# A change to a kernel

A Trainium2 kernel in raw Bass. Each change is traced through the code before it is run; then its result is given, and at the end why.

## The inputs

From the reference program:

~~~python
kernel_name = 'mk_xattn_ffn_d2_seqx_r8_2a8dde'
~~~

The reference program's inputs, by name, type and shape:

~~~text
x: float32 [2, 512, 128]
ctx_1024: float32 [2, 154, 128]
mask_BxS2_bk0: bool [2, 154]
L0_xattn_Wq: float32 [128, 128]
L0_xattn_bq: float32 [128]
L0_xattn_Wk: float32 [128, 128]
L0_xattn_bk: float32 [128]
L0_xattn_Wv: float32 [128, 128]
L0_xattn_bv: float32 [128]
L0_xattn_Wo: float32 [128, 128]
L0_xattn_bo: float32 [128]
L0_xattn_gamma: float32 [128]
L0_xattn_beta: float32 [128]
L0_ffn_wf: float32 [128, 128]
L0_ffn_uf: float32 [128, 128]
L0_ffn_bf: float32 [128]
L0_ffn_wi: float32 [128, 128]
L0_ffn_ui: float32 [128, 128]
L0_ffn_bi: float32 [128]
L0_ffn_wc: float32 [128, 128]
L0_ffn_uc: float32 [128, 128]
L0_ffn_bc: float32 [128]
L0_ffn_wo: float32 [128, 128]
L0_ffn_uo: float32 [128, 128]
L0_ffn_bo: float32 [128]
L0_ffn_in_c: float32 [128]
L1_xattn_Wq: float32 [128, 128]
L1_xattn_bq: float32 [128]
L1_xattn_Wkv: float32 [128, 256]
L1_xattn_bkv: float32 [256]
L1_xattn_Wo: float32 [128, 128]
L1_xattn_bo: float32 [128]
L1_ffn_Wg: float32 [128, 8]
L1_ffn_bg: float32 [8]
L1_ffn_W1: float32 [8, 128, 256]
L1_ffn_b1: float32 [8, 256]
L1_ffn_W2: float32 [8, 256, 128]
L1_ffn_b2: float32 [8, 128]
~~~

## The kernel

This version passes the check below. Parts that the changes do not touch are left out, as marked.

~~~python
from contextlib import ExitStack
import concourse.bass as bass
from concourse import mybir
P = 128
NB = 2
NJ = 4
T = NJ * P
TK = 154
KB = 32
TKP = P + KB
KR = TK - P
H = 16
HD = P // H
HG = 4
HQ = H // HG
GW = 32
E = 8
HC = 2
EPS_LN = 1e-5
EPS_DEN = 1e-6
MASKED = -1.75 * 2.0 ** 127
QK_SCALE = float(HD) ** -0.5
QB = HG * HD
ROW_ONE = 3 * QB
ROWS_SCORE = ROW_ONE + 1
NMW = 4 * HG
ROWS_ALL = ROW_ONE + NMW
SEL_K = ((0, ROW_ONE), (2 * QB, ROW_ONE))
SEL_Q = ((4 * QB, ROWS_SCORE), (5 * QB, ROWS_SCORE))
SEL_ON = (0, 1, 4, 6)
SEL_W = 8 * QB + 1
# ... lines 32 to 36 left out
ALU = mybir.AluOpType
ACT = mybir.ActivationFunctionType
AX = mybir.AxisListType
W_FFN = ("wf", "wi", "wc", "uf", "ui", "uc", "wo", "uo")
C_BQ0, C_BF, C_BI, C_BC, C_INC, C_BOF, C_BK1, C_BQ1, C_B1 = 0, 1, 2, 3, 4, 5, 6, 7, 8
N_COLS = C_B1 + E * HC
R_BO0, R_GAMMA, R_BETA, R_BO1, R_BG = 0, P, 2 * P, 3 * P, 4 * P
R_BK0, R_BV0, R_BV1 = R_BG + E, R_BG + E + P, R_BG + E + 2 * P
N_ROWS = R_BV1 + P
LN_X, LN_R, LN_X1, LN_X2, LN_X3 = range(5)
N_LN = 5
NJ_DVE = 2
T_NORM0, T_NORM1, T_NORM2, T_NORM3, T_TURN, T_PROJ, T_IN, T_GATE, T_PICK, T_COMB, T_NEXT = range(11)
UNIT_PE = {1: (0, T_NORM0), 3: (0, T_NORM1), 4: (0, T_NORM2), 5: (0, T_NORM3), 7: (0, T_TURN), 9: (0, T_PROJ),
           11: (1, T_NORM0), 13: (0, T_IN), 15: (0, T_GATE), 17: (0, T_COMB), 18: (1, T_NORM1), 21: (1, T_NORM2)}
UNIT_ACT = {8: (0, T_PROJ), 13: (0, T_IN), 15: (0, T_GATE), 18: (0, T_COMB)}
UNIT_DVE = {1: (0, T_NORM0), 3: (0, T_NORM1), 4: (0, T_NORM2), 5: (0, T_NORM3), 9: (0, T_PROJ), 11: (1, T_NORM0),
            12: (0, T_IN), 15: (0, T_GATE), 16: (0, T_PICK), 18: (1, T_NORM1), 21: (1, T_NORM2)}
TAIL_PE = {(0, 1): T_TURN, (0, 3): T_PROJ, (3, 0): T_IN, (3, 2): T_GATE, (5, 2): T_COMB}
TAIL_ACT = {(0, 1): T_PROJ, (2, 2): T_NEXT, (3, 0): T_IN, (4, 0): T_GATE, (5, 2): T_COMB}
TAIL_DVE = {(0, 3): T_PROJ, (2, 2): T_IN, (3, 3): T_GATE, (4, 2): T_PICK}
LN_X3_UNIT = 10
LAG = 4
def two_blocks(nc, x, ctxt, mask, w_ctx, w_l0, w_ffn, w_l1, cols, rows, w1, w2, b2, out):
    with ExitStack() as ctx:
        def sb(name, shape, dt=F32):
            return ctx.enter_context(nc.sbuf_tensor(name, shape, dt))
        bank = [ctx.enter_context(nc.psum_tensor(f"bank{i}", [P, 512], F32)) for i in range(8)]
        def sem(name):
            return ctx.enter_context(nc.semaphore(name))
# ... lines 67 to 72 left out
        wf_s = sb("wf_s", [P, 8 * P])
        w3_s = sb("w3_s", [P, 2 * P + E])
        col = sb("col", [P, N_COLS])
# ... lines 76 to 88 left out
        ident = sb("ident", [P, P])
# ... lines 90 to 109 left out
        rstd = sb("rstd", [P, N_LN, NB, NJ])
# ... lines 111 to 117 left out
        a_n = sb("a_n", [P, NB, NJ, P])
        y_t = sb("y_t", [P, NB, NJ, P])
        x_beta = sb("x_beta", [P, NB, NJ, P])
# ... lines 121 to 126 left out
        r_t = sb("r_t", [P, NB, NJ, P])
        x1 = sb("x1", [P, NB, NJ, P])
        z_n = a_n
        z_f = q0
        NPR = 2 * (HG + 1)
# ... lines 132 to 136 left out
        cell = y_t[:].rearrange("p b j d -> p b (j d)")
        uo_half = sb("uo_half", [P, P])
        h_f = cell
        x2 = x_t
        x2_bo = x_beta
        s_n = a_n
# ... lines 143 to 145 left out
        NH = 2 * HC
        NEC = 3
# ... lines 148 to 202 left out
        ld_wf = sem("ld_wf")
# ... lines 204 to 207 left out
        b1_ready = sem("b1_ready")
        ld_w2 = sem("ld_w2")
        pool_step = sem("pool_step")
        consts_ready = sem("consts_ready")
        dve_step = sem("dve_step")
        eps_ready = sem("eps_ready")
        r_ready = sem("r_ready")
        bq0_ready = sem("bq0_ready")
        v_pad = sem("v_pad")
        v_ready = sem("v_ready")
        wk_scaled = sem("wk_scaled")
        sel_zero = sem("sel_zero")
        sel_ready = sem("sel_ready")
# ... lines 221 to 236 left out
        rstd_ready = sem("rstd_ready")
# ... lines 238 to 245 left out
        v0_ready = sem("v0_ready")
# ... lines 247 to 249 left out
        gate_c_mm = sem("gate_c_mm")
        gate_c_ready = sem("gate_c_ready")
        a_ready = sem("a_ready")
        a_ready_act = sem("a_ready_act")
        a_tr = sem("a_tr")
        a_f_ready = sem("a_f_ready")
        y_ready = sem("y_ready")
        q0_mm = sem("q0_mm")
        q0_neg = sem("q0_neg")
        q0_exp = sem("q0_exp")
        q0_ready = sem("q0_ready")
        num_mm = sem("num_mm")
        u_ready = sem("u_ready")
        att0_mm = sem("att0_mm")
        x_beta_ready = sem("x_beta_ready")
        z_ready = sem("z_ready")
# ... lines 266 to 270 left out
        cell_ready = sem("cell_ready")
        uo_ready = sem("uo_ready")
        h_mm = sem("h_mm")
        h_act = sem("h_act")
        h_tr = sem("h_tr")
        x2_ready = sem("x2_ready")
        s_ready = sem("s_ready")
# ... lines 278 to 328 left out
        UPB = H + HQ
        UNITS = [(hq, i) for hq in range(HQ) for i in range(HG + 1)]
        UNITS_ALL = NB * UPB
        RING = (0, 1, 6, 7)
        ST = (0, 1, 6)
        PV = 4
        TB = (2, 3)
        XP = ((4, 5), (2, 3))
        K_BANK = (0, 2, 3)
        K_PAIRS = [range(3 * k, min(3 * k + 3, HQ * NB)) for k in range(3)]
        OUT = ((0, slice(0, NJ), XP[0][1]), (1, slice(0, NJ // 2), XP[1][1]), (1, slice(NJ // 2, NJ), XP[0][0]))
        NM = NB * HQ
        SPM = 2 * NJ
        ITEMS = [("turn", 0), ("proj", 0), ("turn", 1), ("proj", 1), ("query", 0), ("query", 1)]
# ... lines 343 to 351 left out
        FIRST = 6
        ALONE = ITEMS.index(("max", 0)) + 6
        PER_UNIT = (3, 2, 2, 2, 2)
        def items_upto(u):
            a, i = divmod(u + 1, HG + 1)
            return min(len(ITEMS), ALONE + a * sum(PER_UNIT) + sum(PER_UNIT[:i]))
        def items_after(u):
            return range(items_upto(u - 1) if u >= 0 else 0, items_upto(u))
        for m in range(NM):
            assert ITEMS.index(("max", m)) < items_upto(m * (HG + 1) - 2 if m else -1)
        ITEM_BANK, BEFORE, LAST = [], [], {}
# ... lines 363 to 367 left out
        def item_bank(kind, m):
            return bank[ITEM_BANK[ITEMS.index((kind, m))]]
        def spread_bank(n):
            return XP[1][1] if n < 2 or n >= E else XP[0][1]
        LN_ORDER = [(LN_X, 0), (LN_X, 1), (LN_R, 0), (LN_X1, 0), (LN_R, 1), (LN_X1, 1), (LN_X2, 0), (LN_X2, 1),
                    (LN_X3, 0), (LN_X3, 1)]
        def ln_count(n, b):
            return LN_ORDER.index((n, b)) + 1
        def pv_done(u):
            return u // (HG + 1) * 2 + (2 if u % (HG + 1) == HG else 1)
# ... lines 378 to 401 left out
        def _(pool):
            steps = [0]
            def link(ins):
                steps[0] += 1
                ins.then_inc(pool_step, 1)
                pool.wait_ge(pool_step, steps[0])
# ... lines 408 to 414 left out
            def rstd_of(n, b):
                k = ln_count(n, b)
                pool.wait_ge(var_ready, k)
                pool.tensor_tensor(rstd[:, n, b], vare[:, n, b], m_half[:], ALU.pow).then_inc(rstd_ready, 1)
                pool.wait_ge(rstd_ready, k)
                pool.wait_ge(mean_ready, k)
                pool.tensor_tensor(mean_rstd[:, n, b], neg_mean[:, n, b], rstd[:, n, b], ALU.mult)\
                    .then_inc(mean_rstd_ready, 1)
            def weight_lo(k):
                pool.wait_ge(w_hi, k + 1)
                w, h, lo = (w2_s, w2_h, w2_l) if k < 4 else (w1_s, w1_h, w1_l)
                s = slice(2 * (k % 4), 2 * (k % 4) + 2)
                pool.tensor_tensor(lo[:, s], w[:, s], h[:, s].bitcast(F32), ALU.subtract).then_inc(w_lo, 1)
            def add_rows(dst, src, off, b, done):
                v = row[:, off:off + P].rearrange("p (o d) -> p o d", o=1).broadcast_to([P, NJ, P])
                pool.tensor_tensor(dst[:, b], src[:, b], v, ALU.add).then_inc(done, 1)
# ... lines 431 to 475 left out
            pool.wait_ge(v_ready, 1)
            pool.wait_ge(cell_ready, 1)
            weight_lo(0)
            weight_lo(1)
            pool.wait_ge(cell_ready, 2)
            weight_lo(2)
            for b in range(NB):
# ... lines 483 to 489 left out
            def scaled_lo(n):
                pool.wait_ge(ec_hi, n + 1)
                pool.tensor_tensor(ec_l[:, n % NEC], ec[:, n % NEC], ec_h[:, n % NEC].bitcast(F32),
                                   ALU.subtract).then_inc(ec_lo, 1)
            def one_row(b):
                pool.wait_ge(logit_mm, b + 1)
                pool.memset(e_f[0:1, b], 1.0).then_inc(e_one, 1)
# ... lines 497 to 507 left out
        def _(act):
            act.dma_start(ctx_t[:, :, 0:TK], ctxt).then_inc(ld_ctx, 16)
            act.dma_start(wc_s[:], w_ctx).then_inc(ld_ctx, 16)
            act.dma_start(col[:], cols).then_inc(ld_col, 16)
            act.dma_start(mask_u[:, :, 0:TK], mask).then_inc(ld_mask, 16)
            def copy_out(src, dst, ready, n, done):
                act.wait_ge(ready, n)
                nc.scalar.activation(dst, src, ACT.Copy).then_inc(done, 1)
            def weight_hi(k):
                act.wait_ge(ld_w2 if k < 4 else ld_b1, 16)
                w, h = (w2_s, w2_h) if k < 4 else (w1_s, w1_h)
                s = slice(2 * (k % 4), 2 * (k % 4) + 2)
                nc.scalar.activation(h[:, s], w[:, s], ACT.Copy).then_inc(w_hi, 1)
            def values_out(b):
                act.wait_ge(v0_ready, b + 1)
                nc.scalar.activation(v1[:, b, 0], bank[b][:, 2 * P:3 * P], ACT.Copy)
                nc.scalar.activation(v1[:, b, 1], bank[2 + b][:, 2 * P:3 * P], ACT.Copy).then_inc(v1_ready, 1)
            def normalise(n, b, src, dst, ready, first=NJ_DVE):
                act.wait_ge(mean_rstd_ready, ln_count(n, b))
                for j in range(first, NJ):
                    last = nc.scalar.activation(dst[:, b, j], src(b, j), ACT.Identity,
                                                bias=mean_rstd[:, n, b, j:j + 1], scale=rstd[:, n, b, j:j + 1])
                last.then_inc(ready, 1)
            def key_exp(b):
                act.wait_ge(k0_neg, b + 1)
                nc.scalar.activation(k0_e[:, b], k0_m[:, b], ACT.Exp).then_inc(k0_exp, 1)
            def query_exp(b):
                act.wait_ge(q0_mm, b + 1)
                if b == 0:
                    act.wait_ge(bq0_ready, 1)
                nc.scalar.activation(q_m[:, b], bank[6 + b][:], ACT.Relu, bias=bq0_neg[:], scale=-1.0)\
                  .then_inc(q0_neg, 1)
                act.wait_ge(q0_neg, b + 1)
                nc.scalar.activation(q_e[:, b], q_m[:, b], ACT.Exp, scale=-1.0).then_inc(q0_exp, 1)
            def denominator(b):
                act.wait_ge(kv0_ready, b + 1)
                act.wait_ge(q0_ready, b + 1)
                nc.scalar.activation(den[:, b], q0[:, b], ACT.Identity, bias=eps_den[:],
                                     scale=kv0[:, b, P:P + 1]).then_inc(den_ready, 1)
            act.wait_ge(eps_ready, 1)
            nc.scalar.activation(exp_warm[:], eps_den[0:1, :], ACT.Exp)
            act.wait_ge(ld_ctx, 32)
            wk = wc_s[:, 3 * P:4 * P]
            nc.scalar.activation(wk, wk, ACT.Copy, scale=QK_SCALE).then_inc(wk_scaled, 1)
            normalise(LN_X, 0, lambda b, j: x_t[:, b, j], a_n, a_ready_act)
            copy_out(bank[6][:], a_f[:, 0], a_tr, 1, a_f_ready)
# ... lines 554 to 557 left out
            nc.scalar.activation(k_hl[:, 0], bank[5][:, 0:NB * TKP], ACT.Identity, bias=bk1_q[:],
                                 scale=1.0).then_inc(k_hi, 1)
            query_exp(0)
            copy_out(bank[7][:], a_f[:, 1], a_tr, 2, a_f_ready)
# ... lines 562 to 572 left out
            masked = mask_u[:].rearrange("o b (q k) -> o b q k", q=1).broadcast_to([1, NB, HQ, TKP])
            nc.scalar.activation(k_f[ROW_ONE:ROWS_SCORE], masked, ACT.Copy, scale=MASKED).then_inc(kf_ready, 1)
            for k, pairs in enumerate(K_PAIRS):
                n = len(pairs) * TKP
# ... lines 577 to 579 left out
            act.wait_ge(kf_ready, 1 + len(K_PAIRS))
            def keys_of(g):
                own = head_of[0:ROWS_ALL, g:g + 1]
                nc.scalar.activation(kz[0:ROWS_ALL, :, :, g], k_f[0:ROWS_ALL], ACT.Copy, scale=own)\
                  .then_inc(kz_ready, 1)
                nc.scalar.activation(kz_t[0:ROWS_ALL, :, :, g], k_f[0:ROWS_ALL, :, :, P:TKP], ACT.Copy, scale=own)\
                  .then_inc(kz_ready, 1)
            keys_of(0)
            keys_of(1)
            normalise(LN_X1, 0, lambda b, j: x1[:, b, j], z_n, z_ready_act)
            copy_out(bank[6][:], z_f[:, 0], z_tr, 1, z_f_ready)
            act.wait_ge(ld_wf, 16)
            nc.scalar.activation(uo_half[:], wf_s[:, 7 * P:8 * P], ACT.Copy, scale=0.5).then_inc(uo_ready, 1)
            act.wait_ge(r_ready, 2)
            normalise(LN_R, 1, lambda b, j: y_t[:, b, j], y_t, y_ready, 0)
            for step in range(NB):
                bias = gate0 if step == 0 else gate1
                for g in range(3):
                    act.wait_ge(gates_mm, 3 * step + g + 1)
                    nc.scalar.activation(g_act[:, step, g], bank[3 * step + g][:], ACT.Tanh,
                                         bias=bias[:, g:g + 1], scale=1.0 if g == 2 else 0.5).then_inc(gates_act, 1)
                if step == 0:
                    normalise(LN_X1, 1, lambda b, j: x1[:, b, j], z_n, z_ready_act)
                    copy_out(bank[7][:], z_f[:, 1], z_tr, 2, z_f_ready)
                    for k in range(4):
                        weight_hi(k)
            keys_of(2)
            keys_of(3)
            for k in range(4, 8):
                weight_hi(k)
            act.wait_ge(hot_ready, 1)
            nc.scalar.activation(pick_e[:], hot[:].rearrange("p (e o) -> p e o", o=1).broadcast_to([3 * E, E, P]),
                                 ACT.Copy).then_inc(pick_ready, 1)
            for b in range(NB):
                act.wait_ge(h_mm, b + 1)
                nc.scalar.activation(h_f[:, b], bank[b][:], ACT.Tanh, bias=col[:, C_BOF:C_BOF + 1],
                                     scale=1.0).then_inc(h_act, 1)
            def turn_out(b):
                copy_out(item_bank("turn", b)[:], s_f[:, b], s_tr, b + 1, s_f_ready)
            def query_hi(b):
                act.wait_ge(q1_mm, b + 1)
                if b == 1:
                    act.wait_ge(k_mm, len(K_PAIRS))
                nc.scalar.activation(q_hl[b][:, 0], item_bank("proj", b)[:], ACT.Identity, bias=col[:, C_BQ1:C_BQ1 + 1],
                                     scale=1.0).then_inc(q_hi, 1)
            def query_out(m):
                b, q = divmod(m, HQ)
                act.wait_ge(q_mm, m + 1)
                if b == 1:
                    act.wait_ge(kz_ready, 2 * HG)
                nc.scalar.activation(q_s[0:ROWS_SCORE, b, q], item_bank("query", m)[0:ROWS_SCORE], ACT.Identity,
                                     bias=one_row[:], scale=1.0).then_inc(q_ready, 1)
            def max_out(m):
                b, q = divmod(m, HQ)
                src = item_bank("max", m)[ROW_ONE:ROWS_ALL, 0:T // 2].bitcast(BF16)
                copy_out(src, q_s[ROW_ONE:ROWS_ALL, b, q], nm_tr, m + 1, nm_f_ready)
            def item(i):
                kind, m = ITEMS[i]
                if kind == "turn":
                    turn_out(m)
                elif kind == "proj":
                    query_hi(m)
                elif kind == "query":
                    query_out(m)
                elif kind == "max":
                    max_out(m)
            def exps(u):
                act.wait_ge(st_mm, u + 1)
                if u >= NPR:
                    act.wait_ge(pv_mm, pv_done(u - NPR))
                nc.scalar.activation(prob[:, u % NPR], bank[ST[u % 3]][:], ACT.Exp).then_inc(prob_ready, 1)
            def group_out(m):
                b, hq = divmod(m, HQ)
                act.wait_ge(pv_mm, pv_done(b * UPB + hq * (HG + 1) + HG))
                nc.scalar.activation(o_ev[b][hq], bank[PV][:], ACT.Copy).then_inc(o_ev_ready, 1)
# ... lines 655 to 668 left out
            def scaled_hi(n):
                act.wait_ge(ec_ready, n + 1)
                nc.scalar.activation(ec_h[:, n % NEC], ec[:, n % NEC], ACT.Copy).then_inc(ec_hi, 1)
            def hidden(n, c):
                g = n * HC + c
                act.wait_ge(h1_mm, g + 1)
                if g >= NH:
                    act.wait_ge(y_mm, (g - NH) // HC + 1)
                nc.scalar.activation(hid_h[:, g % NH], bank[RING[g % 4]][:], ACT.Relu).then_inc(hid_hi, 1)
# ... lines 678 to 714 left out
        def _(pe):
            def transposes(dst, src, done):
                for j in range(NJ):
                    last = pe.transpose(dst[:, j * P:(j + 1) * P], src[:, j], ident[:])
                last.then_inc(done, 1)
            def context(b, copies):
                if copies:
                    pe.wait_ge(ctx_rep_ready, 1)
                    pe.matmul(bank[2 + b][:, 0:3 * P], ctx_rep[:, b], wc_s[:, 0:3 * P], start=True, stop=True)\
                      .then_inc(ctx_b_mm, 1)
                else:
                    pe.matmul(bank[b][:, 0:3 * P], ctx_t[:, b, 0:P], wc_s[:, 0:3 * P], start=True, stop=True)\
                      .then_inc(ctx_a_mm, 1)
            def turn_a(b):
                pe.wait_ge(a_ready, b + 1)
                pe.wait_ge(a_ready_act, b + 1)
                transposes(bank[6 + b], a_n[:, b], a_tr)
            def queries(b):
                pe.wait_ge(ld_w0, 16)
                pe.wait_ge(a_f_ready, b + 1)
                pe.matmul(bank[6 + b][:], w0_s[:, 0:P], a_f[:, b], start=True, stop=True).then_inc(q0_mm, 1)
            def state(b):
                pe.wait_ge(k0_ready, b + 1)
                pe.wait_ge(v0_ready, b + 1)
                if b == 1:
                    pe.wait_ge(b1_ready, 1)
                    pe.wait_ge(k_lo, 1)
                o = bank[4 + b][:, 0:P + 1]
                pe.matmul(o, k0[:, b, 0], v0[:, b, 0], start=True, stop=False)
                pe.matmul(o, k0[0:KR, b, 1], v0[0:KR, b, 1], start=False, stop=True).then_inc(kv0_mm, 1)
            def bias_rows(b):
                pe.wait_ge(kv0_ready, b + 1)
                pe.wait_ge(ld_row, 16)
                pe.wait_ge(ones_ready, 1)
                bo = row[0:1, R_BO0:R_BO0 + P].rearrange("p (o d) -> p o d", o=1).broadcast_to([1, NJ, P])
                pe.matmul(bank[4 + b][:], ones_r[:], bo, start=True, stop=False)
            def numerator(b):
                pe.wait_ge(kv0_ready, b + 1)
                pe.wait_ge(q0_ready, b + 1)
                pe.matmul(bank[6 + b][:], kv0[:, b, 0:P], q0[:, b], start=True, stop=True).then_inc(num_mm, 1)
            def project(b):
                pe.wait_ge(u_ready, b + 1)
                for j in range(NJ):
                    last = pe.matmul(bank[4 + b][:, j * P:(j + 1) * P], u_f[:, b, j * P:(j + 1) * P],
                                     w0_s[:, P:2 * P], start=False, stop=j == NJ - 1)
                last.then_inc(att0_mm, 1)
            def select(out, windows, q, parts):
                for k, (at, n) in enumerate(windows):
                    mm = pe.matmul(out[0:n], sel[:, q, at:at + n], parts[:, k], start=k == 0, stop=k == 1)
                return mm
            def keys_picked():
                pe.wait_ge(v1_ready, NB)
                pe.wait_ge(sel_ready, len(SEL_ON))
                for k, pairs in enumerate(K_PAIRS):
                    for i in pairs:
                        q, b = divmod(i, NB)
                        c = i % 3 * TKP
                        last = select(bank[K_BANK[k]][:, c:c + TKP], SEL_K, q, k_hl[:, :, b * TKP:b * TKP + TKP])
                    last.then_inc(k_mm, 1)
            def gate_constants():
                pe.wait_ge(ld_wf, 16)
                for g in range(3):
                    last = pe.matmul(bank[1][:, g:g + 1], wf_s[:, (3 + g) * P:(4 + g) * P], col[:, C_INC:C_INC + 1],
                                     start=True, stop=True)
                last.then_inc(gate_c_mm, 1)
            def turn_z(b):
                pe.wait_ge(z_ready, b + 1)
                pe.wait_ge(z_ready_act, b + 1)
                transposes(bank[6 + b], z_n[:, b], z_tr)
# ... lines 784 to 790 left out
            pe.wait_ge(consts_ready, 3)
            pe.transpose(bank[5][0:E * HC, T - P:T], col[:, C_B1:C_B1 + E * HC], ident[:]).then_inc(k1_mm, 1)
            turn_a(0)
            context(1, False)
            queries(0)
            context(1, True)
            turn_a(1)
            state(0)
            queries(1)
            numerator(0)
            bias_rows(0)
            state(1)
            keys_picked()
            project(0)
            numerator(1)
            bias_rows(1)
            gate_constants()
            project(1)
            pe.wait_ge(gate_c_ready, 1)
            turn_z(0)
            pe.wait_ge(kf_ready, 1 + len(K_PAIRS))
            pe.wait_ge(z_f_ready, 1)
            for g in range(3):
                pe.matmul(bank[g][:], wf_s[:, g * P:(g + 1) * P], z_f[:, 0], start=True, stop=True)\
                  .then_inc(gates_mm, 1)
            pe.wait_ge(gates_act, 1)
            pe.matmul(bank[0][:], wf_s[:, 6 * P:7 * P], z_f[:, 0], start=True, stop=False)
            turn_z(1)
            pe.wait_ge(z_f_ready, 2)
            for g in range(3):
                pe.matmul(bank[3 + g][:], wf_s[:, g * P:(g + 1) * P], z_f[:, 1], start=True, stop=False)
            pe.wait_ge(cell_ready, 1)
            for g in range(3):
                pe.matmul(bank[3 + g][:], wf_s[:, (3 + g) * P:(4 + g) * P], cell[:, 0], start=False, stop=True)\
                  .then_inc(gates_mm, 1)
            pe.wait_ge(gates_act, 2)
            pe.matmul(bank[1][:], wf_s[:, 6 * P:7 * P], z_f[:, 1], start=True, stop=False)
            pe.wait_ge(uo_ready, 1)
            pe.wait_ge(cell_ready, 2)
            for b in range(NB):
                pe.matmul(bank[b][:], uo_half[:], cell[:, 1], start=False, stop=True).then_inc(h_mm, 1)
            for b in range(NB):
                pe.wait_ge(h_act, b + 1)
                for j in range(NJ):
                    last = pe.transpose(bank[6 + b][:, j * P:(j + 1) * P], h_f[:, b, j * P:(j + 1) * P], ident[:])
# ... lines 836 to 838 left out
            def turn_in(b):
                pe.wait_ge(s_ready, b + 1)
                pe.wait_ge(s_ready_act, b + 1)
                transposes(item_bank("turn", b), s_n[:, b], s_tr)
            def project_q(b):
                pe.wait_ge(s_f_ready, b + 1)
                pe.matmul(item_bank("proj", b)[:], w3_s[:, 0:P], s_f[:, b], start=True, stop=True).then_inc(q1_mm, 1)
            def query(m):
                b, q = divmod(m, HQ)
                pe.wait_ge(q_lo, b + 1)
                select(item_bank("query", m)[:], SEL_Q, q, q_hl[b]).then_inc(q_mm, 1)
            def scores(n):
                m, i = divmod(n, SPM)
                b, q = divmod(m, HQ)
                j, g = i // 2, i % 2 * 2
                if i == 0:
                    pe.wait_ge(q_ready, m + 1)
                if n == 0:
                    pe.wait_ge(kz_ready, 2 * HG)
                pe.matmul(item_bank("score", n)[:, 0:2 * TK].rearrange("p (g k) -> p g k", k=TK),
                          q_s[0:ROWS_SCORE, b, q, j * P:(j + 1) * P], kz[0:ROWS_SCORE, b, q, g:g + 2, 0:TK],
                          start=True, stop=True).then_inc(score_mm, 1)
            def max_turn(m):
                b, q = divmod(m, HQ)
                pe.wait_ge(nm_parts, m + 1)
                to = item_bank("max", m)[ROW_ONE:ROWS_ALL, 0:T // 2].bitcast(BF16)
                for j in range(NJ):
                    last = pe.transpose(to[:, j * P:(j + 1) * P], nm_part[:, b, q, j], ident_b[:])
                last.then_inc(nm_tr, 1)
            def wait_item(i):
                kind, m = ITEMS[i]
                pe.wait_ge({"turn": s_f_ready, "proj": q_lo, "query": q_ready, "score": max_taken,
                            "max": nm_f_ready}[kind], m + 1)
            def item(i):
                if BEFORE[i] is not None:
                    wait_item(BEFORE[i])
                kind, m = ITEMS[i]
                {"turn": turn_in, "proj": project_q, "query": query, "score": scores, "max": max_turn}[kind](m)
            def st(u):
                b, n = divmod(u, UPB)
                hq, i = UNITS[n]
                pe.wait_ge(nm_f_ready, b * HQ + hq + 1)
                if u >= 3:
                    pe.wait_ge(prob_ready, u - 2)
                stack = kz[0:ROWS_ALL, b, hq, i, 0:P] if i < HG else kz_t[0:ROWS_ALL, b, hq].rearrange("p g k -> p (g k)")
                pe.matmul(bank[ST[u % 3]][:], stack, q_s[0:ROWS_ALL, b, hq], start=True, stop=True).then_inc(st_mm, 1)
            def pv(u):
                b, n = divmod(u, UPB)
# ... lines 887 to 945 left out
            def comb_spread(n):
                b, e = divmod(n, E)
                if e == 0:
                    pe.wait_ge(comb_f_ready, b + 1)
                    pe.wait_ge(pick_ready, 1)
                pe.wait_ge(*((ec_ready, n) if n else (o_normed, HQ + 2)))
                if n == 2:
                    pe.wait_ge(o_ev_ready, NB * HQ)
                pe.matmul(bank[spread_bank(n)][:], pick_e[:, e], comb_f[:, b], start=True, stop=True)\
                  .then_inc(comb_b_mm, 1)
# ... lines 956 to 984 left out
            def y_turn(k):
                b, tiles, to = OUT[k]
                pe.wait_ge(y_f_ready, k + 1)
                for j in range(tiles.start, tiles.stop):
                    last = pe.transpose(bank[to][:, j * P:(j + 1) * P], y_f[:, b, j * P:(j + 1) * P], ident[:])
                last.then_inc(y_tr, 1)
# ... lines 991 to 1021 left out
        def _(dve):
            steps = [0]
            def link(ins):
                steps[0] += 1
                ins.then_inc(dve_step, 1)
                dve.wait_ge(dve_step, steps[0])
            def ln_stats(n, b, src):
                for j in range(NJ):
                    last = dve.bn_stats(stats[:, n, b, j], src[:, j])
                link(last)
                for j in range(NJ):
                    last = dve.bn_aggr(mv[:, n, b, j], stats[:, n, b, j])
                link(last)
                dve.tensor_scalar(vare[:, n, b], mv[:, n, b, :, 1], EPS_LN, None, ALU.add).then_inc(var_ready, 1)
                dve.tensor_scalar(neg_mean[:, n, b], mv[:, n, b, :, 0], -1.0, None, ALU.mult).then_inc(mean_ready, 1)
            def ln_apply(n, b, src, dst, tiles=NJ):
                dve.wait_ge(rstd_ready, ln_count(n, b))
                for j in range(tiles):
                    last = dve.scalar_tensor_tensor(out=dst[:, b, j], in0=src[:, b, j], scalar=mv[:, n, b, j, 0:1],
                                                    in1=rstd[:, n, b, j:j + 1].broadcast_to([P, P]),
                                                    op0=ALU.subtract, op1=ALU.mult)
                return last
            def by_tile(ap):
                return ap.rearrange("p (j d) -> p j d", j=NJ)
            dve.memset(ctx_t[:, :, TK:TKP], 0.0).then_inc(pad_ready, 1)
# ... lines 1047 to 1070 left out
            dve.tensor_scalar(bq0_1[:], col[:, C_BQ0:C_BQ0 + 1], 1.0, None, ALU.add)
            dve.tensor_scalar(bq0_neg[:], col[:, C_BQ0:C_BQ0 + 1], -1.0, None, ALU.mult).then_inc(bq0_ready, 1)
            def keys_values(b):
                dve.wait_ge(ctx_a_mm, b + 1)
                dve.tensor_tensor(k0_b[:, b, 0], bank[b][:, 0:P], row[:, R_BK0:R_BK0 + P], ALU.add)
                dve.wait_ge(ctx_b_mm, b + 1)
                link(dve.tensor_tensor(k0_b[:, b, 1], bank[2 + b][:, 0:P], row[:, R_BK0:R_BK0 + P], ALU.add))
                dve.tensor_scalar(k0_m[:, b], k0_b[:, b], 0.0, None, ALU.min).then_inc(k0_neg, 1)
                dve.tensor_tensor(v0[:, b, 0, 0:P], bank[b][:, P:2 * P], row[:, R_BV0:R_BV0 + P], ALU.add)
                dve.tensor_tensor(v0[:, b, 1, 0:P], bank[2 + b][:, P:2 * P], row[:, R_BV0:R_BV0 + P],
                                  ALU.add).then_inc(v0_ready, 1)
            def keys_phi(b):
                dve.wait_ge(k0_exp, b + 1)
                dve.scalar_tensor_tensor(out=k0[:, b], in0=k0_b[:, b], scalar=1.0, in1=k0_e[:, b],
                                         op0=ALU.add, op1=ALU.max).then_inc(k0_ready, 1)
            def state(b):
                dve.wait_ge(kv0_mm, b + 1)
                dve.tensor_copy(kv0[:, b], bank[4 + b][:, 0:P + 1]).then_inc(kv0_ready, 1)
            def queries_phi(b):
                dve.wait_ge(q0_exp, b + 1)
                dve.scalar_tensor_tensor(out=q0[:, b], in0=bank[6 + b][:], scalar=bq0_1[:], in1=q_e[:, b],
                                         op0=ALU.add, op1=ALU.max).then_inc(q0_ready, 1)
            def reciprocal(b, j0=0, j1=NJ):
                dve.wait_ge(den_ready, b + 1)
                c = slice(j0 * P, j1 * P)
                dve.reciprocal(rden[:, b, c], den[:, b, c]).then_inc(rden_ready, j1 - j0)
            def quotient(b):
                dve.wait_ge(rden_ready, NJ * (b + 1))
                dve.wait_ge(num_mm, b + 1)
                dve.tensor_tensor(u_f[:, b], bank[6 + b][:], rden[:, b], ALU.mult).then_inc(u_ready, 1)
            gamma = row[:, R_GAMMA:R_GAMMA + P].rearrange("p (o d) -> p o d", o=1).broadcast_to([P, NJ, P])
            def residual(b):
                dve.wait_ge(att0_mm, b + 1)
                dve.tensor_tensor(y_t[:, b], by_tile(bank[4 + b][:]), a_n[:, b], ALU.add).then_inc(r_ready, 1)
                dve.wait_ge(r_ready, b + 1)
                ln_stats(LN_R, b, y_t[:, b])
            def centred(b):
                for j in range(NJ):
                    last = dve.scalar_tensor_tensor(out=r_t[:, b, j], in0=y_t[:, b, j],
                                                    scalar=mv[:, LN_R, b, j, 0:1], in1=gamma[:, j],
                                                    op0=ALU.subtract, op1=ALU.mult)
                link(last)
            def first_x1():
                dve.wait_ge(rstd_ready, ln_count(LN_R, 0))
                dve.wait_ge(x_beta_ready, 1)
                for j in range(NJ):
                    last = dve.scalar_tensor_tensor(out=x1[:, 0, j], in0=r_t[:, 0, j],
                                                    scalar=rstd[:, LN_R, 0, j:j + 1], in1=x_beta[:, 0, j],
                                                    op0=ALU.mult, op1=ALU.add)
                link(last)
                ln_stats(LN_X1, 0, x1[:, 0])
            def second_x1():
                dve.wait_ge(y_ready, 1)
                link(dve.tensor_tensor(r_t[:, 1], y_t[:, 1], gamma, ALU.mult))
                dve.wait_ge(x_beta_ready, 2)
                link(dve.tensor_tensor(x1[:, 1], r_t[:, 1], x_beta[:, 1], ALU.add))
                ln_stats(LN_X1, 1, x1[:, 1])
            def gate_constants():
                dve.wait_ge(gate_c_mm, 1)
                dve.tensor_tensor(gate0[:, 2:3], bank[1][:, 2:3], col[:, C_BC:C_BC + 1], ALU.add)
                dve.tensor_scalar(gate0[:, 0:1], bank[1][:, 0:1], col[:, C_BF:C_BF + 1], 0.5, ALU.add, ALU.mult)
                dve.tensor_scalar(gate0[:, 1:2], bank[1][:, 1:2], col[:, C_BI:C_BI + 1], 0.5, ALU.add, ALU.mult)
                dve.tensor_scalar(gate1[:, 0:2], col[:, C_BF:C_BF + 2], 0.5, None, ALU.mult)
                dve.tensor_copy(gate1[:, 2:3], col[:, C_BC:C_BC + 1])
                dve.tensor_scalar(c0_half[:], col[:, C_INC:C_INC + 1], 0.5, None, ALU.mult).then_inc(gate_c_ready, 1)
            def values_pad():
                dve.memset(v_a[:], 0.0)
                link(dve.memset(v_b[:], 0.0))
                dve.memset(v_a[:, :, :, HD:HD + 1], 1.0)
                for g in range(HG):
                    last = dve.memset(v_b[KB * g:KB * g + KB, :, :, GW * g + HD:GW * g + HD + 1], 1.0)
                last.then_inc(v_pad, 1)
            def cell_step(step):
                dve.wait_ge(gates_act, 3 * step + 1)
                if step == 0:
                    dve.tensor_scalar(g_f[:, 0], g_act[:, 0, 0], 1.0, c0_half[:], ALU.add, ALU.mult)
                else:
                    dve.scalar_tensor_tensor(out=g_f[:, 1], in0=g_act[:, 1, 0], scalar=1.0, in1=cell[:, 0],
                                             op0=ALU.add, op1=ALU.mult)
                dve.wait_ge(gates_act, 3 * step + 3)
                link(dve.scalar_tensor_tensor(out=g_i[:, step], in0=g_act[:, step, 1], scalar=1.0,
                                              in1=g_act[:, step, 2], op0=ALU.add, op1=ALU.mult))
                dve.scalar_tensor_tensor(out=cell[:, step], in0=g_i[:, step], scalar=0.5 if step == 0 else 1.0,
                                         in1=g_f[:, step], op0=ALU.mult, op1=ALU.add).then_inc(cell_ready, 1)
                dve.wait_ge(cell_ready, step + 1)
            ln_apply(LN_X, 0, x_t, a_n, NJ_DVE).then_inc(a_ready, 1)
            dve.wait_ge(ld_row_k, 16)
            keys_values(0)
            ln_apply(LN_X, 1, x_t, a_n, NJ_DVE).then_inc(a_ready, 1)
            keys_phi(0)
            queries_phi(0)
            state(0)
            keys_values(1)
            dve.wait_ge(k_hi, 1)
            dve.scalar_tensor_tensor(out=k_hl[:, 1], in0=bank[5][:, 0:NB * TKP], scalar=bk1_q[:],
                                     in1=k_hl[:, 0].bitcast(F32), op0=ALU.add, op1=ALU.subtract).then_inc(k_lo, 1)
            reciprocal(0)
            keys_phi(1)
            quotient(0)
            queries_phi(1)
            state(1)
            reciprocal(1, 0, 4)
            dve.wait_ge(ld_row, 16)
            residual(0)
            centred(0)
            first_x1()
            ln_apply(LN_X1, 0, x1, z_n, NJ_DVE).then_inc(z_ready, 1)
            quotient(1)
            gate_constants()
            residual(1)
            values_pad()
            second_x1()
            cell_step(0)
            ln_apply(LN_X1, 1, x1, z_n, NJ_DVE).then_inc(z_ready, 1)
            cell_step(1)
            for b in range(NB):
                dve.wait_ge(h_tr, b + 1)
                dve.tensor_tensor(x2[:, b], by_tile(bank[6 + b][:]), x1[:, b], ALU.add).then_inc(x2_ready, 1)
                dve.wait_ge(x2_ready, b + 1)
                ln_stats(LN_X2, b, x2[:, b])
            for b in range(NB):
                ln_apply(LN_X2, b, x2, s_n, NJ_DVE).then_inc(s_ready, 1)
            def query_lo(b):
                dve.wait_ge(q_hi, b + 1)
                dve.scalar_tensor_tensor(out=q_hl[b][:, 1], in0=item_bank("proj", b)[:], scalar=col[:, C_BQ1:C_BQ1 + 1],
                                         in1=q_hl[b][:, 0].bitcast(F32), op0=ALU.add, op1=ALU.subtract)\
                   .then_inc(q_lo, 1)
            def maximum(n):
# ... lines 1199 to 1202 left out
                dve.tensor_reduce(nmax[:, b, q, j, g:g + 2],
                                  item_bank("score", n)[:, 0:2 * TK].rearrange("p (h k) -> p h k", k=TK),
                                  AX.X, ALU.max, negate=True).then_inc(max_taken, 1)
                if i == SPM - 1:
                    whole, rest = nmax[:, b, q], nm_r1[:, b, q]
# ... lines 1208 to 1213 left out
            def tail(b, piece):
                first, second = (bank[i] for i in TB)
                if piece <= T_NORM3:
# ... lines 1217 to 1221 left out
                    dve.tensor_tensor(o_t[:, b, :, f].rearrange("p j (g d) -> p j g d", d=HD),
                                      view[:, :, 0:HD].rearrange("p (j g) d -> p j g d", j=NJ),
                                      rsum[:, b, hq].rearrange("p (j g o) -> p j g o", j=NJ, o=1)
                                      .broadcast_to([P, NJ, HG, HD]), ALU.mult).then_inc(o_normed, 1)
                    if piece == T_NORM3:
                        dve.wait_ge(o_normed, (b + 1) * HQ)
                        dve.memset(o_done[:], 0.0).then_inc(o_ready, 1)
                elif piece == T_PROJ:
                    dve.wait_ge(att1_mm, b + 1)
                    dve.wait_ge(x2_bo_ready, b + 1)
                    dve.tensor_tensor(x3[:, b], by_tile(second[:]), x2_bo[:, b], ALU.add).then_inc(x3_ready, 1)
                    dve.wait_ge(x3_ready, b + 1)
                    ln_stats(LN_X3, b, x3[:, b])
                elif piece == T_IN:
                    ln_apply(LN_X3, b, x3, e_n, (NJ, NJ_DVE)[b]).then_inc(e_ready, 1)
                elif piece == T_GATE:
                    dve.wait_ge(logit_mm, b + 1)
# ... lines 1239 to 1253 left out
                    def pick(k):
                        return top_f[:, b, :, k:k + 1].broadcast_to([P, NJ, E])
                    def weight(k):
                        return w_top[:, b, k].rearrange("p (j o) -> p j o", o=1).broadcast_to([P, NJ, E])
# ... lines 1258 to 1271 left out
            def scaled(n):
                b = n // E
                dve.wait_ge(comb_b_mm, n + 1)
                dve.wait_ge(e_one, b + 1)
                if n >= NEC:
                    dve.wait_ge(h1_mm, (n - NEC + 1) * HC)
                dve.tensor_tensor(ec[:, n % NEC], bank[spread_bank(n)][:], e_f[:, b], ALU.mult).then_inc(ec_ready, 1)
            def hidden_lo(g):
                dve.wait_ge(hid_hi, g + 1)
                dve.scalar_tensor_tensor(out=hid_l[:, g % NH], in0=bank[RING[g % 4]][:], scalar=0.0,
                                         in1=hid_h[:, g % NH].bitcast(F32), op0=ALU.max, op1=ALU.subtract)\
                   .then_inc(hid_lo, 1)
            def finish(k):
                b, tiles, to = OUT[k]
                dve.wait_ge(y_tr, k + 1)
                dve.tensor_tensor(res[:, b, tiles], by_tile(bank[to][:])[:, tiles], x3[:, b, tiles], ALU.add)\
                   .then_inc(res_ready, 1)
# ... lines 1289 to 1316 left out
def kernel(**inputs):
# ... lines 1318 to 1321 left out
    def by_feature(m):
        return m.reshape(m.shape[:-1] + (H, HD)).swapaxes(-1, -2).reshape(m.shape)
# ... lines 1324 to 1344 left out
    for name, v in laid.items():
        v = np.ascontiguousarray(v)
        arrays[f"in_{name}"] = v
        args.append(nc.dram_tensor(f"in_{name}", v.shape, mybir.dt.from_np(v.dtype), kind="ExternalInput").ap())
    args.append(nc.dram_tensor("out_x", (NB, T, P), F32, kind="ExternalOutput").ap())
# ... lines 1350 to 1353 left out
~~~

## The check

Each version is built for the chip and then run in the instruction-level simulator with its race detector on. The run must end, and the outputs must be finite and agree with the reference within bounds. A version can fail by a data race, a semaphore race, a deadlock, NaN or inf, wrong values, a read of memory that it has not written, or a refusal by the build. The simulator fills memory that was never written with NaN and refuses most reads of bytes that still belong to an earlier tile.

## Change 1, to the kernel above

~~~diff
--- before.py
+++ after.py
@@ -211,7 +211,6 @@
         consts_ready = sem("consts_ready")
         dve_step = sem("dve_step")
         eps_ready = sem("eps_ready")
-        r_ready = sem("r_ready")
         bq0_ready = sem("bq0_ready")
         v_pad = sem("v_pad")
         v_ready = sem("v_ready")
@@ -253,7 +252,6 @@
         a_ready_act = sem("a_ready_act")
         a_tr = sem("a_tr")
         a_f_ready = sem("a_f_ready")
-        y_ready = sem("y_ready")
         q0_mm = sem("q0_mm")
         q0_neg = sem("q0_neg")
         q0_exp = sem("q0_exp")
@@ -586,12 +584,12 @@
                   .then_inc(kz_ready, 1)
             keys_of(0)
             keys_of(1)
+            keys_of(2)
             normalise(LN_X1, 0, lambda b, j: x1[:, b, j], z_n, z_ready_act)
             copy_out(bank[6][:], z_f[:, 0], z_tr, 1, z_f_ready)
+            keys_of(3)
             act.wait_ge(ld_wf, 16)
             nc.scalar.activation(uo_half[:], wf_s[:, 7 * P:8 * P], ACT.Copy, scale=0.5).then_inc(uo_ready, 1)
-            act.wait_ge(r_ready, 2)
-            normalise(LN_R, 1, lambda b, j: y_t[:, b, j], y_t, y_ready, 0)
             for step in range(NB):
                 bias = gate0 if step == 0 else gate1
                 for g in range(3):
@@ -603,17 +601,15 @@
                     copy_out(bank[7][:], z_f[:, 1], z_tr, 2, z_f_ready)
                     for k in range(4):
                         weight_hi(k)
-            keys_of(2)
-            keys_of(3)
+            for b in range(NB):
+                act.wait_ge(h_mm, b + 1)
+                nc.scalar.activation(h_f[:, b], bank[b][:], ACT.Tanh, bias=col[:, C_BOF:C_BOF + 1],
+                                     scale=1.0).then_inc(h_act, 1)
             for k in range(4, 8):
                 weight_hi(k)
             act.wait_ge(hot_ready, 1)
             nc.scalar.activation(pick_e[:], hot[:].rearrange("p (e o) -> p e o", o=1).broadcast_to([3 * E, E, P]),
                                  ACT.Copy).then_inc(pick_ready, 1)
-            for b in range(NB):
-                act.wait_ge(h_mm, b + 1)
-                nc.scalar.activation(h_f[:, b], bank[b][:], ACT.Tanh, bias=col[:, C_BOF:C_BOF + 1],
-                                     scale=1.0).then_inc(h_act, 1)
             def turn_out(b):
                 copy_out(item_bank("turn", b)[:], s_f[:, b], s_tr, b + 1, s_f_ready)
             def query_hi(b):
@@ -742,12 +738,13 @@
                 o = bank[4 + b][:, 0:P + 1]
                 pe.matmul(o, k0[:, b, 0], v0[:, b, 0], start=True, stop=False)
                 pe.matmul(o, k0[0:KR, b, 1], v0[0:KR, b, 1], start=False, stop=True).then_inc(kv0_mm, 1)
-            def bias_rows(b):
+            def addends(b):
                 pe.wait_ge(kv0_ready, b + 1)
                 pe.wait_ge(ld_row, 16)
                 pe.wait_ge(ones_ready, 1)
                 bo = row[0:1, R_BO0:R_BO0 + P].rearrange("p (o d) -> p o d", o=1).broadcast_to([1, NJ, P])
                 pe.matmul(bank[4 + b][:], ones_r[:], bo, start=True, stop=False)
+                pe.matmul(bank[4 + b][:], ident[:], a_n[:, b].rearrange("p j d -> p (j d)"), start=False, stop=False)
             def numerator(b):
                 pe.wait_ge(kv0_ready, b + 1)
                 pe.wait_ge(q0_ready, b + 1)
@@ -798,16 +795,16 @@
             state(0)
             queries(1)
             numerator(0)
-            bias_rows(0)
+            addends(0)
             state(1)
+            gate_constants()
             keys_picked()
             project(0)
             numerator(1)
-            bias_rows(1)
-            gate_constants()
+            addends(1)
+            turn_z(0)
             project(1)
             pe.wait_ge(gate_c_ready, 1)
-            turn_z(0)
             pe.wait_ge(kf_ready, 1 + len(K_PAIRS))
             pe.wait_ge(z_f_ready, 1)
             for g in range(3):
@@ -1101,30 +1098,22 @@
             gamma = row[:, R_GAMMA:R_GAMMA + P].rearrange("p (o d) -> p o d", o=1).broadcast_to([P, NJ, P])
             def residual(b):
                 dve.wait_ge(att0_mm, b + 1)
-                dve.tensor_tensor(y_t[:, b], by_tile(bank[4 + b][:]), a_n[:, b], ALU.add).then_inc(r_ready, 1)
-                dve.wait_ge(r_ready, b + 1)
-                ln_stats(LN_R, b, y_t[:, b])
+                ln_stats(LN_R, b, by_tile(bank[4 + b][:]))
             def centred(b):
                 for j in range(NJ):
-                    last = dve.scalar_tensor_tensor(out=r_t[:, b, j], in0=y_t[:, b, j],
+                    last = dve.scalar_tensor_tensor(out=r_t[:, b, j], in0=by_tile(bank[4 + b][:])[:, j],
                                                     scalar=mv[:, LN_R, b, j, 0:1], in1=gamma[:, j],
                                                     op0=ALU.subtract, op1=ALU.mult)
                 link(last)
-            def first_x1():
-                dve.wait_ge(rstd_ready, ln_count(LN_R, 0))
-                dve.wait_ge(x_beta_ready, 1)
+            def residual_norm(b):
+                dve.wait_ge(rstd_ready, ln_count(LN_R, b))
+                dve.wait_ge(x_beta_ready, b + 1)
                 for j in range(NJ):
-                    last = dve.scalar_tensor_tensor(out=x1[:, 0, j], in0=r_t[:, 0, j],
-                                                    scalar=rstd[:, LN_R, 0, j:j + 1], in1=x_beta[:, 0, j],
+                    last = dve.scalar_tensor_tensor(out=x1[:, b, j], in0=r_t[:, b, j],
+                                                    scalar=rstd[:, LN_R, b, j:j + 1], in1=x_beta[:, b, j],
                                                     op0=ALU.mult, op1=ALU.add)
                 link(last)
-                ln_stats(LN_X1, 0, x1[:, 0])
-            def second_x1():
-                dve.wait_ge(y_ready, 1)
-                link(dve.tensor_tensor(r_t[:, 1], y_t[:, 1], gamma, ALU.mult))
-                dve.wait_ge(x_beta_ready, 2)
-                link(dve.tensor_tensor(x1[:, 1], r_t[:, 1], x_beta[:, 1], ALU.add))
-                ln_stats(LN_X1, 1, x1[:, 1])
+                ln_stats(LN_X1, b, x1[:, b])
             def gate_constants():
                 dve.wait_ge(gate_c_mm, 1)
                 dve.tensor_tensor(gate0[:, 2:3], bank[1][:, 2:3], col[:, C_BC:C_BC + 1], ALU.add)
@@ -1170,18 +1159,19 @@
             queries_phi(1)
             state(1)
             reciprocal(1, 0, 4)
+            gate_constants()
             dve.wait_ge(ld_row, 16)
             residual(0)
             centred(0)
-            first_x1()
+            residual_norm(0)
             ln_apply(LN_X1, 0, x1, z_n, NJ_DVE).then_inc(z_ready, 1)
             quotient(1)
-            gate_constants()
             residual(1)
+            centred(1)
+            residual_norm(1)
+            ln_apply(LN_X1, 1, x1, z_n, NJ_DVE).then_inc(z_ready, 1)
+            cell_step(0)
             values_pad()
-            second_x1()
-            cell_step(0)
-            ln_apply(LN_X1, 1, x1, z_n, NJ_DVE).then_inc(z_ready, 1)
             cell_step(1)
             for b in range(NB):
                 dve.wait_ge(h_tr, b + 1)
~~~

### Trace

1. The hunks, in order.
   - Semaphores `r_ready` and `y_ready` go.
   - ACT: `keys_of(2)` moves before `normalise(LN_X1, 0)`, and `keys_of(3)` after the copy of `z_f[:, 0]`. The `LN_R, 1` normalise in `y_t` and its wait `r_ready >= 2` go. The `h_f` tanh loop moves ahead of `weight_hi(4..7)` and `pick_e`.
   - PE: `bias_rows` becomes `addends`, with an added matmul of `ident` and `a_n[:, b]` into bank 4+b.
   - PE order: `gate_constants()` (bank 1, columns 0:3) moves ahead of `keys_picked()`; `turn_z(0)` (bank 6) moves ahead of `project(1)`.
   - DVE: `residual` takes statistics straight from bank 4+b, `centred` reads that bank, and `residual_norm(b)` serves both batches.
   - DVE order: `gate_constants` moves before `residual(0)`, and `values_pad` after `cell_step(0)`.

2. `keys_of(2)` and `keys_of(3)`. They read `k_f` after `act.wait_ge(kf_ready, 1 + len(K_PAIRS))`, which still precedes them. `kz_ready` still ends at 8, and `scores(0)` waits for `2 * HG` = 8. `query_out` at b=1 comes later in the same ACT stream. The counts hold.

3. Removed wait `r_ready >= 2` on ACT. Did anything else lean on it? The tanh reads `gate0`/`gate1`, behind `gates_mm`. PE issues those matmuls only after `pe.wait_ge(gate_c_ready, 1)`, which stays. `uo_half` has its own `ld_wf` wait. `y_t` now serves only as `cell` and `h_f` in the printed lines. Nothing printed is left exposed.

4. The `h_f` loop. `h_f[:, 0]` overwrites `cell[:, 0]`, and `act.wait_ge(h_mm, 1)` follows `cell_ready >= 2` on PE, so DVE's read of `cell[:, 0]` in `cell_step(1)` is complete. `h_f[:, 1]` overwrites `cell[:, 1]` after `h_mm >= 2`, when both PE reads are done. `uo_ready` is incremented earlier on ACT, so there is no circular wait.

5. `addends`. For b=0, the `a_n[:, 0]` writers are covered by `a_ready >= 1` and `a_ready_act >= 1` in the earlier `turn_a(0)`; for b=1 by `turn_a(1)`. Both operands are fp32 SBUF tensors with K=128 and 512 moving columns, one bank. The flags run start=True for the bias row, False for the identity, False for four projection matmuls. The Trainium skill's page on PSUM says a first matmul clears the bits for the whole bank and later ones accumulate where bits are set. The bias row writes all 512 columns, so every later piece adds. The sum is bias + `a_n` + projection, the old residual.

6. Does `z_n = a_n` overwrite the new operand too early? `ln_apply(LN_X1, 0)` follows `dve.wait_ge(att0_mm, 1)`, raised by `project(0)` behind `addends(0)`; matmuls complete in program order. ACT's half waits `mean_rstd_ready >= 4`, which descends from the same statistics. For b=1, `att0_mm >= 2` serves. It closes.

7. Longer life of banks 4 and 5. DVE reads them in `bn_stats` and `centred`; one PSUM tensor input per instruction is legal. The next printed writer is `bank[3 + g]` with `z_f[:, 1]`, behind `turn_z(1)` and `z_ready >= 2`. The second `z_ready` increment follows `centred(1)` and its `link`. The reads end before the writes.

8. LN counts. `LN_ORDER` gives R0=3, X1_0=4, R1=5, X1_1=6. DVE makes statistics in that order: `residual(0)`, `residual_norm(0)`, `residual(1)`, `residual_norm(1)`. The waits on `rstd_ready` are 3, 4, 5, 6. `x_beta_ready` is waited at 1 and 2, as before.

9. `turn_z(0)` before `project(1)`. It needs `z_ready >= 1`, which needs `att0_mm >= 1`, `x_beta_ready >= 1` and rstd counts; `project(0)` precedes it. `z_ready_act >= 1` needs `kf_ready`, hence `k_mm` from the earlier `keys_picked`. Bank 6 held numerator 0, read by `quotient(0)` before `u_ready` 1, which `project(0)` waited for. No cycle and no clobber.

10. `values_pad` later on DVE. Could Pool wait for `v_pad` before supplying rstd 6, which DVE now needs first? Pool's lines 431 to 475 are left out. The printed continuation waits `v_ready >= 1` and then `cell_ready >= 1`, which fits value copies after the norms, but the position is unseen. No finding rests on it.

11. PE `gate_constants()`. Previous contents of bank 1: `context(1, False)` writes `bank[1][:, 0:3 * P]`. Readers are DVE `keys_values(1)` (columns 0:256) and ACT `nc.scalar.activation(v1[:, b, 0], bank[b][:, 2 * P:3 * P], ACT.Copy)` at b=1 (columns 256:384). The new write is `bank[1][:, g:g + 1]`, 128 partitions, g = 0, 1, 2. DVE's reads are done, since `state(1)` waits `v0_ready >= 2`, incremented after them.

12. Is the ACT read done? `values_out(1)` signals through `v1_ready`. The only printed PE wait for it is `pe.wait_ge(v1_ready, NB)` in `keys_picked()`. In the old order `gate_constants()` came after that; now it comes before. Its own wait is `pe.wait_ge(ld_wf, 16)`, a DMA count. The preceding waits are `k0_ready >= 2`, `v0_ready >= 2`, `b1_ready >= 1`, `k_lo >= 1` and, in `addends(0)`, `kv0_ready >= 1`.

13. Could one of those imply `values_out(1)` through ACT's order? `k0_ready` 2 descends from `k0_exp` 2, and DVE's `reciprocal(0)` before it needs `den_ready` 1. `k_lo` descends from `k_hi`, printed before the left-out ACT lines 562 to 572. A call of `values_out(1)` placed ahead of `key_exp(1)` or `denominator(0)` would help. The calls are not printed. `values_out(1)` waits for `v0_ready` 2, raised after the `k0_neg` 2 that frees `key_exp(1)`, so the later position is the more natural one, and no printed wait orders the pair.

14. The columns are disjoint, yet the conflict stands: the Trainium skill's PSUM page counts a TensorE write against a ScalarE read in one bank and quadrant as a collision, even at disjoint columns. The wait `act.wait_ge(v0_ready, b + 1)` guards exactly such a pair between DVE and ACT.

15. DVE `gate_constants` moved: it waits `gate_c_mm >= 1`, raised before `keys_picked`, and PE needs nothing from later DVE work for it. No hang there. `keys_picked` writes banks 0, 2 and 3, away from bank 1.

16. Weighing: values, counts and the new accumulation hold. The exposed place is PE's write to bank 1 beside ACT's read of the same bank in `values_out(1)`, whose guard `v1_ready >= 2` now comes one call too late. The left-out ACT order could still cover it, and the left-out Pool order is a smaller hang risk. The forecast is a PSUM bank conflict, met before any other fault.

Verdict before the run: it fails with a data race (chance of passing: 37 in 100).

### Result

The version failed with a data race.

~~~text
PsumBankConflict: PSUM bank conflict (core 0): PE WRITE(bank1) and the earlier Activation READ(bank1) both use PSUM bank 1, partitions 0-31, and nothing orders them: the earlier instruction is Activation instruction #24 and engine PE is only synchronized with Activation instructions through #23.
Prior Instruction I-303 : ACT Activation wait:S[v0_ready]>=2 out=[dt.float32@early_set+768:[[1536, 128], [1, 128]]] in=[dt.float32@bank1_set+256:[[512, 128], [1, 128]], 0, 1, 0] func=ActivationFunctionType.Copy 
Current Instruction I-752 :  PE Matmult wait:S[ld_wf]>=16 out=[dt.float32@bank1_set:[[512, 128], [1, 1]]] in=[dt.float32@col_set+4:[[24, 128], [1, 1]], dt.float32@wf_s_set+384:[[1024, 128], [1, 128]]] start_tensor_calc=True stop_tensor_calc=True tile_size=(128, 128) tile_position=(0, 0) 
~~~

## Trying a fix

Step 12 of the trace found this fault. Activation instruction #24, I-303, is `values_out(1)` reading `bank[1]`; PE's I-752 waits only for `ld_wf` >= 16. PE's `gate_constants()` must wait for `v1_ready` >= 2 before its first matmul.

~~~diff
--- before.py
+++ after.py
@@ -771,4 +771,5 @@
             def gate_constants():
                 pe.wait_ge(ld_wf, 16)
+                pe.wait_ge(v1_ready, NB)
                 for g in range(3):
                     last = pe.matmul(bank[1][:, g:g + 1], wf_s[:, (3 + g) * P:(4 + g) * P], col[:, C_INC:C_INC + 1],
~~~

The second `v1_ready` increment sits on the very read that I-303 names, so the bank 1 write now follows it. PE made the same wait at this point before the change, at the head of `keys_picked()`, so it adds no circular wait there. The count stays 2. The remaining risk is the later `values_pad()`: left-out Pool lines could wait for `v_pad` before rstd count 6, and unseen buffer aliases could expose the moved key copies. Chance of passing: 77 in 100.

The patched version passed the check.

The pass confirms that the wait on `v1_ready` closes the conflict and that no second fault shows in the check; the patched version was not run on a chip. "The second `v1_ready` increment sits on the very read that I-303 names" is false: it sits on the next copy, of `bank[3]`, which ACT runs after that read. The patch cures the fault, keeps the moves and gives up only `gate_constants()` overlapping these copies.

## Why change 1 failed

The deciding rule is per bank and quadrant, not per column. The Trainium skill's PSUM page states it: a TensorE write beside a ScalarE read there raises `PSUM_COLLISION`, and the reader mostly gets wrong data. Before the change `gate_constants()` stood after `keys_picked()`, whose wait protected it. A chip would be harmed whenever the two overlap in time, likely in `v1`; not run.

The trace in hindsight. The forecast was right, by the real cause. Steps 11 to 14 decided it. Step 12 is incomplete where it says "The preceding waits are `k0_ready >= 2`, `v0_ready >= 2`, `b1_ready >= 1`, `k_lo >= 1`" plus `kv0_ready >= 1`: among others, PE has also waited for `a_f_ready` 2 and `q0_ready` 1. Neither covers the read, as the message shows. Step 13 rested on the unprinted position of the `values_out(1)` call; the message settles that the read lies just beyond what PE knows. Step 10 left Pool's order open. The patched version keeps `values_pad()` after `cell_step(0)` and passed, so that move causes no hang.

To carry over. When a block of PE matmuls moves ahead of another block, list the waits inside the block it passes, and check every other engine that may still be reading or writing the same PSUM bank and quadrant, whatever its columns.
